# A change to a kernel

A Trainium2 kernel in raw Bass. Each change is traced through the code before it is run; then its result is given, and at the end why.

## The inputs

From the reference program:

~~~python
kernel_name = 'mk_decoder_preln_d4_seqx_r8_5da453'
~~~

The reference program's inputs, by name, type and shape:

~~~text
x: float32 [32, 128, 128]
ctx_1024: float32 [32, 128, 128]
mask_BxS2_ik0: int32 [32, 128]
mask_BxSxS2_fk0: float32 [32, 128, 128]
L0_attn_in_proj_w: float32 [800, 128]
L0_attn_conv_w: float32 [512, 4]
L0_attn_conv_b: float32 [512]
L0_attn_dt_bias: float32 [32]
L0_attn_A_log: float32 [32]
L0_attn_D_skip: float32 [32]
L0_attn_norm_w: float32 [256]
L0_attn_out_proj_w: float32 [128, 256]
L0_attn_ln_w: float32 [128]
L0_attn_ln_b: float32 [128]
L0_xattn_Wq1: float32 [128, 512]
L0_xattn_Wk1: float32 [128, 512]
L0_xattn_Wv1: float32 [128, 512]
L0_xattn_Wk2: float32 [128, 512]
L0_xattn_Wv2: float32 [128, 512]
L0_xattn_Wo: float32 [512, 128]
L0_xattn_bo: float32 [128]
L0_ffn_gate_w: float32 [16, 128]
L0_ffn_gate_bias: float32 [16]
L0_ffn_Wg: float32 [16, 64, 128]
L0_ffn_Wu: float32 [16, 64, 128]
L0_ffn_Wd: float32 [16, 128, 64]
L0_ffn_Ws_g: float32 [128, 128]
L0_ffn_Ws_u: float32 [128, 128]
L0_ffn_Ws_d: float32 [128, 128]
L1_attn_Wc_down: float32 [128, 64]
L1_attn_Wq_up: float32 [64, 128]
L1_attn_Wkv_up: float32 [64, 16]
L1_attn_Wc_proj: float32 [128, 128]
L1_xattn_Wq: float32 [128, 128]
L1_xattn_bq: float32 [128]
L1_xattn_Wk: float32 [128, 128]
L1_xattn_bk: float32 [128]
L1_xattn_Wv: float32 [128, 128]
L1_xattn_bv: float32 [128]
L1_xattn_Wo: float32 [128, 128]
L1_xattn_bo: float32 [128]
L1_ffn_rw1: float32 [128, 128]
L1_ffn_rb1: float32 [128]
L1_ffn_rw2: float32 [128, 8]
L1_ffn_rb2: float32 [8]
L1_ffn_ew1: float32 [8, 128, 256]
L1_ffn_eb1: float32 [8, 256]
L1_ffn_ew2: float32 [8, 256, 128]
L1_ffn_eb2: float32 [8, 128]
L2_attn_wq: float32 [128, 128]
L2_attn_bq: float32 [128]
L2_attn_wk: float32 [128, 128]
L2_attn_bk: float32 [128]
L2_attn_wv: float32 [128, 128]
L2_attn_bv: float32 [128]
L2_xattn_wq: float32 [128, 128]
L2_xattn_wk: float32 [128, 128]
L2_xattn_wv: float32 [128, 128]
L2_xattn_fc_w: float32 [128, 128]
L2_xattn_fc_b: float32 [128]
L2_xattn_rel_table: float32 [511, 16]
L2_ffn_Wr: float32 [128, 8]
L2_ffn_Wu: float32 [7, 128, 512]
L2_ffn_Wg: float32 [7, 128, 512]
L2_ffn_Wd: float32 [7, 512, 128]
L2_ffn_Wu_s: float32 [128, 512]
L2_ffn_Wg_s: float32 [128, 512]
L2_ffn_Wd_s: float32 [512, 128]
L3_attn_key_param: float32 [1, 32, 128]
L3_attn_Wq: float32 [128, 128]
L3_attn_bq: float32 [128]
L3_attn_Wk: float32 [128, 128]
L3_attn_bk: float32 [128]
L3_attn_Wv: float32 [128, 128]
L3_attn_bv: float32 [128]
L3_attn_Wo: float32 [128, 128]
L3_attn_bo: float32 [128]
L3_xattn_Wout: float32 [128, 128]
L3_xattn_bout: float32 [128]
L3_ffn_weight_q: int8 [128, 128]
L3_ffn_weight_scale: float32 [128]
L3_ffn_bias: float32 [128]
~~~

## The kernel

This version passes the check below. Parts that the changes do not touch are left out, as marked.

~~~python
import concourse.bass as bass
import concourse.mybir as mybir
import numpy as np
from contextlib import ExitStack
F32 = mybir.dt.float32
BF16 = mybir.dt.bfloat16
ALU = mybir.AluOpType
ACT = mybir.ActivationFunctionType
AX = mybir.AxisListType
NB = 32
T = 128
D = 128
GROUP = 4
NG = NB // GROUP
BANK = 512
# ... lines 16 to 26 left out
    def sbuf(self, name, shape, dtype=F32):
        return self.ctx.enter_context(self.nc.sbuf_tensor(f"{self.name}_{name}", shape, dtype, side=self.side))
    def psum(self, name, shape, dtype=F32):
        return self.ctx.enter_context(self.nc.psum_tensor(f"{self.name}_{name}", shape, dtype))
    def sem(self, name):
        handle = self.nc.alloc_semaphore(f"{self.name}_{name}")
        self.sems.append(handle)
        return handle
# ... lines 35 to 40 left out
        self.eng, self.sem, self.n, self.base = eng, sem, 0, 0
    def then(self, ins):
        self.n += 1
        ins.then_inc(self.sem, 1)
        self.eng.wait_ge(self.sem, self.base + self.n)
def groups(eng, order, body, n=NG):
    body(0, True)
    if order is not None:
        per, order.n = order.n, 0
# ... lines 50 to 54 left out
def pipelined(eng, order, start, body, per=None):
    start()
    before = order.n if order is not None else 0
# ... lines 58 to 68 left out
        order.base, order.n = base + (NG // 2 - 1) * 2 * per, 0
    body(NG - 1, 1, True)
def bcast(ap, shape, axis):
    return ap.unsqueeze(axis).broadcast_to(shape)
def layernorm_stats(nc, dve, order, x, i, stats, moments, pad, count=GROUP):
    for u in range(count):
        last = nc.vector.bn_stats(stats[:, u, :], x[:, i * count + u, :])
# ... lines 76 to 78 left out
        last = nc.vector.bn_aggr(moments[:, u, :], stats[:, u, :])
# ... lines 80 to 86 left out
        last = nc.vector.tensor_scalar(h[:, u, :], x[:, i * count + u, :], moments[:, u, 0:1], rstd[:, u:u + 1],
                                       ALU.subtract, ALU.mult)
    return last
HEADS = 16
HD = D // HEADS
HALF = HEADS // 2
UNITS = 2 * GROUP
QUAD = 32
OWN = 4 * (4 * QUAD + HD)
def attention16_biased(nc, name, x, const, w, at, ctx_t):
    scale = float(HD) ** -0.5
    UNITS16 = 2 * NB
    with ExitStack() as ctx:
        L = Layer(nc, ctx, name, at.side)
# ... lines 101 to 106 left out
        q_t = L.sbuf("q_t", [D, 2, GROUP * T])
# ... lines 108 to 112 left out
        bias = L.sbuf("bias", [T, HEADS, T])
# ... lines 114 to 118 left out
        update = L.sbuf("update", [T, GROUP, D])
# ... lines 120 to 126 left out
        normed = L.sem("normed")
# ... lines 128 to 148 left out
        TURN_H, QUERIES, KEYS, VALUES, PROJECT = 1, 2, 3, 4, 6
# ... lines 150 to 167 left out
                        last = nc.tensor.transpose(p_misc[:, u * T:(u + 1) * T], h[:, u, :], const["ident"][:, :])
# ... lines 169 to 188 left out
                def scores(g):
                    s, half = divmod(g, 2)
                    j, u = divmod(s, GROUP)
                    pe.wait_ge(spread_ready, s + 1)
                    if g >= 2:
                        pe.wait_ge(taken, g - 1)
                    for k in range(2):
                        strip = slice(QUAD * (2 * half + k), QUAD * (2 * half + k + 1))
                        last = nc.tensor.matmul(p_score[g % 2][:, k, :, :], q_t[strip, j % 2, u * T:(u + 1) * T],
                                                spread[strip, s % 4, :, :], start=True, stop=True)
                    last.then_inc(scored, 1)
# ... lines 200 to 401 left out
def attention16_turned(nc, name, x, const, w, at, ctx_t=None, latent=False, causal=False, key_mask=False,
                       qkv_bias=False, out_bias=False):
    scale = float(HD) ** -0.5
    with ExitStack() as ctx:
        L = Layer(nc, ctx, name, at.side)
# ... lines 407 to 413 left out
        q_t = L.sbuf("q_t", [D, 2, GROUP * T])
# ... lines 415 to 427 left out
        update = L.sbuf("update", [T, GROUP, D])
        scaled_bq = L.sbuf("scaled_bq", [D, 1])
# ... lines 430 to 445 left out
        normed = L.sem("normed")
# ... lines 447 to 457 left out
        reduced = L.sem("reduced")
# ... lines 459 to 476 left out
        TURN_H, LATENT, QUERIES, KEYS, VALUES, PROJECT = 1, 2, 3, 4, 5, 7
        with nc.Block() as block:
# ... lines 479 to 497 left out
                        last = nc.tensor.transpose(p_misc[:, u * T:(u + 1) * T], h[:, u, :], const["ident"][:, :])
# ... lines 499 to 526 left out
                def scores(b):
                    q = b // GROUP % 2
                    pe.wait_ge(spread_k_ready, b + 1)
                    if b >= 1:
                        pe.wait_ge(top_t_ready, b)
                    if b >= 2:
                        pe.wait_ge(expd, 2 * b - 3)
                    for i in range(4):
                        out, row = score_buffer(b, i // 2)[:, i % 2, :, :], slice(QUAD * i, QUAD * i + 1)
                        if causal:
                            nc.tensor.matmul(out, ident_b[:, :], bcast(causal_b[:, :], [T, 4, T], 1), start=True, stop=False)
                        if key_mask:
                            nc.tensor.matmul(out, ones_b[row, :], bcast(mask_f[row, q, tokens(b)], [1, 4, T], 1),
                                             start=True, stop=False)
                    for i in range(4):
                        nc.tensor.matmul(score_buffer(b, i // 2)[:, i % 2, :, :], q_t[strip_of(i), q, tokens(b)],
                                         spread_k[strip_of(i), b % 2, :, :], start=not masks, stop=True).then_inc(scored, 1)
# ... lines 544 to 616 left out
            def _(act):
# ... lines 618 to 641 left out
                def exponentials(b):
                    if b >= 2:
                        act.wait_ge(weighed, b - 1)
                    for half in range(2):
                        act.wait_ge(shifted, 4 * b + 2 * half + 2)
                        bias = {"bias": mask_col[:, b:b + 1]} if key_mask else {}
# ... lines 648 to 719 left out
                    nc.vector.tensor_copy(ident_b[:, :], const["ident"][:, :])
# ... lines 721 to 788 left out
def attention8(nc, name, x, const, w, at, ctx_t):
    HEADS8, HD8, KEYS, BLOCKS = 8, 64, 2 * T, 4
    PER = 3 * BLOCKS
    with ExitStack() as ctx:
        L = Layer(nc, ctx, name, at.side)
# ... lines 794 to 800 left out
        q_t = L.sbuf("q_t", [T, 2, BLOCKS, GROUP * T])
        keys = L.sbuf("keys", [T, 2, BLOCKS, GROUP, KEYS])
# ... lines 803 to 809 left out
        update = L.sbuf("update", [T, D])
# ... lines 811 to 818 left out
        normed = L.sem("normed")
# ... lines 820 to 859 left out
        with nc.Block() as block:
# ... lines 861 to 869 left out
            def _(pe):
# ... lines 871 to 880 left out
                        last = nc.tensor.transpose(out[:, u * T:(u + 1) * T], h[:, u, :], const["ident"][:, :])
# ... lines 882 to 896 left out
                def scores(g):
                    s, half = divmod(g, 2)
                    j, u = divmod(s, GROUP)
                    pe.wait_ge(evicted, slot["qk", j, 5 + 6 * half] + 1)
                    if g >= 2:
                        pe.wait_ge(expd, g - 1)
                    for b in (2 * half, 2 * half + 1):
                        for odd in range(2):
                            rows = slice(HD8 * odd, HD8 * (odd + 1))
                            last = nc.tensor.matmul(p_score[g % 2][:, odd, b % 2 * KEYS:(b % 2 + 1) * KEYS],
                                                    q_t[rows, j % 2, b, u * T:(u + 1) * T], keys[rows, j % 2, b, u, :],
                                                    start=True, stop=True)
                    last.then_inc(scored, 1)
# ... lines 910 to 1114 left out
def experts(nc, name, x, const, w, at, kind):
# ... lines 1116 to 1121 left out
    PAIRS, ROWS = NG // 2, 2 * GROUP
# ... lines 1123 to 1126 left out
    with ExitStack() as ctx:
        L = Layer(nc, ctx, name, at.side)
# ... lines 1129 to 1164 left out
        normed = L.sem("normed")
# ... lines 1166 to 1195 left out
        with nc.Block() as block:
# ... lines 1197 to 1200 left out
            def _(pe):
# ... lines 1202 to 1208 left out
                        last = nc.tensor.transpose(p_misc[:, u * T:(u + 1) * T], h[:, g % 2, u, :], const["ident"][:, :])
# ... lines 1210 to 1216 left out
                def route_logits(j):
# ... lines 1218 to 1220 left out
                    for n in range(2):
                        source = h_t[:, (2 * j + n) % 4, :] if gated else r1[:, n, :]
                        for u in range(GROUP):
                            row = n * GROUP + u
# ... lines 1225 to 1227 left out
                def turn_weights(g):
# ... lines 1229 to 1233 left out
                    for u in range(GROUP):
                        row = g % 2 * GROUP + u
# ... lines 1236 to 1320 left out
            def _(act):
# ... lines 1322 to 1354 left out
                for k in range(NS):
# ... lines 1356 to 1359 left out
                    bias = {} if gated else {"bias": w["eb1"][:, k % steps:k % steps + 1]}
# ... lines 1361 to 1380 left out
            def _(dve):
# ... lines 1382 to 1388 left out
                flat = lambda t: t[:, :, :].rearrange("p u g -> p (u g)")
# ... lines 1390 to 1551 left out
def experts_attention(nc, name, x, const, w, at):
# ... lines 1553 to 1556 left out
    PAIRS, ROWS = NG // 2, 2 * GROUP
    NS = NG * steps
    when = dict(out_before=1, turn=(2, 4), r1=(6, 8), logits=10, route=(12, 14, 16, 19), out=18, weights=(23, 25))
    scale = float(D) ** -0.5
    BASE = [2 * steps * (g // 2) + (when["out"] + 1, 2 * steps + when["out_before"] + 1)[g % 2] for g in range(NG)]
    END = BASE[NG - 1] + 15
    def group_at(k, off):
        return BASE.index(k - off) if k - off in BASE else None
    with ExitStack() as ctx:
        L = Layer(nc, ctx, name, at.side)
# ... lines 1567 to 1601 left out
        q_t = L.sbuf("q_t", [D, GROUP * T])
# ... lines 1603 to 1611 left out
        normed = L.sem("normed")
# ... lines 1613 to 1652 left out
        with nc.Block() as block:
# ... lines 1654 to 1657 left out
            def _(pe):
# ... lines 1659 to 1665 left out
                        last = nc.tensor.transpose(p_misc[:, u * T:(u + 1) * T], h[:, g % 2, u, :], const["ident"][:, :])
# ... lines 1667 to 1673 left out
                def route_logits(j):
                    pe.wait_ge(h_t_ready, 2 * j + 2)
                    pe.wait_ge(r1_ready, 2 * j + 2)
                    for n in range(2):
                        source = r1[:, n, :]
                        for u in range(GROUP):
                            row = n * GROUP + u
# ... lines 1681 to 1683 left out
                def turn_weights(g):
# ... lines 1685 to 1689 left out
                    for u in range(GROUP):
                        row = g % 2 * GROUP + u
# ... lines 1692 to 1729 left out
                        last = nc.tensor.transpose(p_att[0][:, u * T:(u + 1) * T], a_h[:, u, :], const["ident"][:, :])
# ... lines 1731 to 1751 left out
                        last = nc.tensor.transpose(p_att[1][:, u * T:(u + 1) * T], probs[:, u, :], const["ident"][:, :])
# ... lines 1753 to 1820 left out
            def _(act):
# ... lines 1822 to 1843 left out
                def att_copy_queries_keys(g):
# ... lines 1845 to 1847 left out
                    nc.scalar.activation(k_t[:, :], p_att[0][:, :], ACT.Identity, bias=w["bk"][:, 0:1]).then_inc(k_ready, 1)
                def att_exponent(g):
                    act.wait_ge(shifted, g + 1)
                    nc.scalar.activation(probs[:, :, :], probs[:, :, :], ACT.Exp, scale=scale).then_inc(expd, 1)
# ... lines 1852 to 1870 left out
                for k in range(NS):
# ... lines 1872 to 1875 left out
                    nc.scalar.activation(act_out[:, k % 4, :], p_gate[k % 2][:, :], ACT.Silu,
                                         bias=w["eb1"][:, k % steps:k % steps + 1]).then_inc(acted, 1)
# ... lines 1878 to 1899 left out
            def _(dve):
# ... lines 1901 to 1906 left out
                def route_top(j, part):
                    if part == 0:
# ... lines 1909 to 1913 left out
                        nc.vector.tensor_tensor(left[:, :, :], raw[:, :, :], bcast(best[:, :, 0], [T, ROWS, n_exp], 2),
                                                ALU.subtract).then_inc(logits_read, 1)
# ... lines 1916 to 1948 left out
                def norm_apply(g):
                    dve.wait_ge(rstd_ready, g + 1)
                    layernorm_apply(nc, x, g, moments[:, g % 2, :, :], rstd[:, g % 2, :], h[:, g % 2, :, :])\
                        .then_inc(normed, 1)
                def add_h(g):
                    dve.wait_ge(normed, g + 1)
# ... lines 1955 to 1974 left out
                def att_shift(g):
                    dve.wait_ge(scored, g + 1)
                    order.then(nc.vector.tensor_reduce(top[:, :], by_token(p_att[0][:, :]), AX.X, ALU.max))
                    nc.vector.tensor_tensor(probs[:, :, :], by_token(p_att[0][:, :]), bcast(top[:, :], [T, GROUP, T], 2),
                                            ALU.subtract).then_inc(shifted, 1)
# ... lines 1980 to 2061 left out
def experts_routed(nc, name, x, const, w, at):
# ... lines 2063 to 2066 left out
    ROWS = TILES * T + NB * T
# ... lines 2068 to 2072 left out
    with ExitStack() as ctx:
        L = Layer(nc, ctx, name, at.side)
# ... lines 2075 to 2124 left out
        normed = L.sem("normed")
# ... lines 2126 to 2155 left out
        with nc.Block() as block:
# ... lines 2157 to 2176 left out
            def _(pe):
                pe.wait_ge(at.loaded, at.count)
                pe.wait_ge(setup, 2)
                def turn_h(j):
                    pe.wait_ge(normed, j + 1)
# ... lines 2182 to 2184 left out
                        last = nc.tensor.transpose(p_turn[j % 2][:, u * T:(u + 1) * T], h[:, j * GROUP + u, :], const["ident"][:, :])
# ... lines 2186 to 2222 left out
                        last = nc.tensor.transpose(p_turn[1][:, u * T:(u + 1) * T], out_t[:, u * T:(u + 1) * T], const["ident"][:, :])
# ... lines 2224 to 2242 left out
                def turn_tile(t):
# ... lines 2244 to 2248 left out
                    nc.tensor.transpose(p_turn[0][:, 0:T], tile_h[:, t % LOADS, :], const["ident"][:, :]).then_inc(tile_turned, 1)
# ... lines 2250 to 2345 left out
            def _(dve):
# ... lines 2347 to 2349 left out
                nc.vector.tensor_copy(before_b[:, :], w["before"][:, :])
# ... lines 2351 to 2358 left out
                def norm_apply(j):
                    dve.wait_ge(rstd_ready, j + 1)
                    layernorm_apply(nc, x, j, moments[:, j, :, :], rstd[:, j, :], h[:, j * GROUP:(j + 1) * GROUP, :])\
                        .then_inc(normed, 1)
# ... lines 2363 to 2490 left out
def state_space(nc, name, x, const, w, at):
    NH, P8, NC = 32, 8, 4
    QH = 8
    QUAD = 32
# ... lines 2495 to 2497 left out
    TAPS = 4
    TILE = 64
    with ExitStack() as ctx:
        L = Layer(nc, ctx, name, at.side)
# ... lines 2502 to 2535 left out
        ones = L.sbuf("ones", [T, 2])
# ... lines 2537 to 2545 left out
        normed = L.sem("normed")
# ... lines 2547 to 2585 left out
        def group_at(g, step):
            i, off = divmod(g - step, NU)
            return i if off == 0 and 0 <= i < NG else None
# ... lines 2589 to 2592 left out
        with nc.Block() as block:
# ... lines 2594 to 2597 left out
            def _(pe):
# ... lines 2599 to 2603 left out
                def turn_h(k):
                    pe.wait_ge(normed, k + 1)
                    out = ring(slot_of(TURNED, k))
                    for u in range(GROUP):
                        last = nc.tensor.transpose(out[:, 0, u * T:(u + 1) * T], h[:, u, :], const["ident"][:, :])
# ... lines 2609 to 2732 left out
            def _(act):
# ... lines 2734 to 2739 left out
                def norm_apply(k):
# ... lines 2741 to 2744 left out
                    for u in range(GROUP):
                        last = nc.scalar.activation(h[:, u, :], x[:, k * GROUP + u, :], ACT.Identity, bias=offset[:, u:u + 1],
                                                    scale=rstd[:, u:u + 1])
                    last.then_inc(normed, 1)
                def apply_output(i):
                    act.wait_ge(o_offset_ready, i + 1)
                    for u in range(GROUP):
                        last = nc.scalar.activation(o[:, u, :], o[:, u, :], ACT.Identity, bias=o_offset[:, u:u + 1],
                                                    scale=o_rstd[:, u:u + 1])
                    last.then_inc(o_ready, 1)
                def pad_block(k, c):
# ... lines 2756 to 2761 left out
                    nc.scalar.activation(conv[:, k % 2, c, :, :], source, ACT.Identity, bias=w["conv_b"][:, c:c + 1],
                                         scale=w["conv_w"][:, c, TAPS - 1:TAPS]).then_inc(evicted, 1)
                def time_exp(k):
                    act.wait_ge(dt_in, k + 1)
                    nc.scalar.activation(dt_raw[:, :, :], dt_raw[:, :, :], ACT.Exp, scale=-1.0).then_inc(dt_exp, 1)
# ... lines 2767 to 2810 left out
            def _(dve):
# ... lines 2812 to 2823 left out
                        nc.vector.tensor_scalar(skip[:, b, :], const["ident"][:, :], w["d_skip"][:, b:b + 1], None, ALU.mult)
# ... lines 2825 to 2832 left out
                def norm_offset(k):
                    dve.wait_ge(rstd_ready, k + 1)
                    if k >= 1:
                        dve.wait_ge(normed, k)
# ... lines 2837 to 2954 left out
            def _(pool):
# ... lines 2956 to 2958 left out
                def add_h(k):
                    pool.wait_ge(normed, k + 1)
# ... lines 2961 to 2978 left out
                def norm_scale(k):
                    if k >= 1:
                        pool.wait_ge(normed, k)
# ... lines 2982 to 3014 left out
def sparse_cross_quantized(nc, name, x, const, w, at, aps):
    S = 32
    ROWS = GROUP * HEADS
    LI = 16
    MAGIC = 12582912.0
    scale = float(HD) ** -0.5
    cross_scale = 1.0 / 32.0
    with ExitStack() as ctx:
        L = Layer(nc, ctx, name, at.side)
        stats = [L.sbuf(f"stats{n}", [T, GROUP, 6]) for n in range(3)]
        moments = [L.sbuf(f"moments{n}", [T, GROUP, 2]) for n in range(3)]
        pad = [L.sbuf(f"pad{n}", [T, 1]) for n in range(3)]
# ... lines 3027 to 3033 stand in the diff
        keys = L.sbuf("keys", [D, HEADS, S])
# ... lines 3035 to 3042 stand in the diff
        offset = [L.sbuf(f"offset{n}", [T, GROUP]) for n in range(3)]
        a_t = L.sbuf("a_t", [T, 4, GROUP * T])
        o_of = L.sbuf("o_of", [T, 4, LI, S])
# ... lines 3046 to 3055 left out
        ones = L.sbuf("ones", [1, T])
# ... lines 3057 to 3063 left out
        p_hq = L.psum("p_hq", [T, BANK])
        p_out = L.psum("p_out", [T, GROUP, D])
        p_s = [L.psum(f"p_s{n}", [T, BANK]) for n in range(4)]
        p_cross = L.psum("p_cross", [T, BANK])
        p_quant = L.psum("p_quant", [T, BANK])
# ... lines 3069 to 3071 left out
        normed = [L.sem(f"normed{n}") for n in range(3)]
        h_turned = [L.sem(f"h_turned{n}") for n in range(2)]
        h_t_ready = [L.sem(f"h_t_ready{n}") for n in range(2)]
        proj = L.sem("proj")
# ... lines 3076 to 3082 stand in the diff
        turned_out = L.sem("turned_out")
        weighed = L.sem("weighed")
# ... lines 3085 to 3089 left out
        kv_ready = L.sem("kv_ready")
        stepped = L.sem("stepped")
        kept = L.sem("kept")
# ... lines 3093 to 3113 left out
        quant_scaled = L.sem("quant_scaled")
        wq_ready = L.sem("wq_ready")
        added = L.sem("added")
        dve_order = L.sem("dve_order")
        SPARSE, CROSS, QUANT = 0, 1, 2
# ... lines 3119 to 3133 stand in the diff
                return blocks[:, :, 0:p], blocks[:, :, p:2 * p]
            inner = blocks[:, :, k:2 * p - k].rearrange("p b (m e) -> p b m e", e=2 * k)
            return inner[:, :, :, 0:k], inner[:, :, :, k:2 * k]
        def ends(t, p, k):
            return bass.AP(t.tensor, t.offset, [t.ap[0], [2 * p, ROWS * S // (2 * p)], [2 * p - k, 2], [1, k]])
# ... lines 3139 to 3141 left out
        with nc.Block() as block:
# ... lines 3143 to 3164 left out
            def _(pe):
                pe.wait_ge(at.loaded, at.count)
                nc.tensor.matmul(p_hq[:, 0:S], w["wk"][:, :], w["key_t"][:, :], start=True, stop=True)\
                    .then_inc(kv_done, 1)
                pe.wait_ge(kv_ready, 2)
                nc.tensor.matmul(p_hq[:, 0:D], k_rep[:, :, :], w["wv"][:, :], start=True, stop=True).then_inc(kv_done, 1)
# ... lines 3171 to 3176 stand in the diff
                def queries(k):
                    pe.wait_ge(h_t_ready[SPARSE], k + 1)
                    nc.tensor.matmul(p_hq[:, :], w["wq"][:, :], h_t[SPARSE][:, :], start=True, stop=True).then_inc(proj, 1)
                strip = lambda b: slice(32 * b, 32 * b + 32)
# ... lines 3181 to 3198 stand in the diff
                            .then_inc(turned, 1)
                def weigh(k, b):
                    pe.wait_ge(turned_out, 4 * k + b + 1)
                    nc.tensor.matmul(p_s[b][:, :], vals_of[:, b, :], a_t[:, b, :], start=True, stop=True).then_inc(weighed, 1)
# ... lines 3203 to 3214 left out
                        last = nc.tensor.transpose(p_out[:, u, :], y_t[:, u * T:(u + 1) * T], const["ident"][:, :])
                    last.then_inc(out_done, 1)
                def cross_turn_h(k):
                    pe.wait_ge(normed[CROSS], k + 1)
# ... lines 3219 to 3221 left out
                        last = nc.tensor.transpose(p_cross[:, u * T:(u + 1) * T], h[CROSS][:, u, :], const["ident"][:, :])
# ... lines 3223 to 3233 left out
                        last = nc.tensor.transpose(p_cross[:, u * T:(u + 1) * T], probs[:, u, :], const["ident"][:, :])
# ... lines 3235 to 3245 left out
                        last = nc.tensor.transpose(p_cross[:, u * T:(u + 1) * T], att[:, u, :], const["ident"][:, :])
                    last.then_inc(att_turned, 1)
                def cross_output(k):
                    pe.wait_ge(att_t_ready, k + 1)
                    nc.tensor.matmul(p_cross[:, :], ones[:, :], bcast(w["cross_bo"][0:1, :], [1, GROUP, D], 1), start=True, stop=False)
                    for u in range(GROUP):
                        last = nc.tensor.matmul(p_cross[:, u * D:(u + 1) * D], att_t[:, u * T:(u + 1) * T],
                                                w["cross_wo"][:, :], start=False, stop=(u == GROUP - 1))
# ... lines 3254 to 3259 stand in the diff
                        last = nc.tensor.transpose(p_quant[:, u * T:(u + 1) * T], q[:, u, :], const["ident"][:, :])
                    last.then_inc(q_turned, 1)
                def product(k):
# ... lines 3263 to 3265 left out
                    for u in range(GROUP):
                        last = nc.tensor.matmul(p_quant[:, u * D:(u + 1) * D], q8_t[:, u * T:(u + 1) * T], wq8[:, :],
# ... lines 3268 to 3290 stand in the diff
                        cross_scores(k)
                    if (k := group_at(g, IN_CROSS + 7)) is not None:
                        cross_transposes(k)
                    if (k := group_at(g, IN_CROSS + 8)) is not None:
                        cross_values(k)
                    if (k := group_at(g, IN_CROSS + 9)) is not None:
                        turn_att(k)
                    if (k := group_at(g, IN_CROSS + 10)) is not None:
                        cross_output(k)
                    if (k := group_at(g, IN_QUANT + 6)) is not None:
# ... lines 3301 to 3306 stand in the diff
                def norm_apply(layer, k):
                    act.wait_ge(offset_ready[layer], k + 1)
                    if k >= 1:
                        act.wait_ge(rounded if layer == QUANT else h_turned[layer], k)
                    for u in range(GROUP):
# ... lines 3312 to 3317 stand in the diff
                def clip_turned(k, b):
                    act.wait_ge(turned, 4 * k + b + 1)
                    nc.scalar.activation(a_t[:, b, :], p_s[b][:, :], ACT.Relu).then_inc(turned_out, 1)
                def copy_weighed(k, b):
                    act.wait_ge(weighed, 4 * k + b + 1)
                    nc.scalar.copy(o_of[:, b, :, :].rearrange("p l t -> p t l"),
                                   p_s[b][:, :].rearrange("p (t l) -> p t l", l=LI)).then_inc(o_of_ready, 1)
                def copy_projected(k, hb):
                    act.wait_ge(projected, 4 * k + hb + 1)
                    nc.scalar.activation(
                        y_t[:, :].rearrange("p (u b q o) -> p b u q o", u=GROUP, b=4, q=4)[:, :, :, hb, :],
                        p_s[hb][:, 0:T].rearrange("p (b u o) -> p b u o", b=4, u=GROUP),
                        ACT.Identity, bias=w["bo"][:, 0:1]).then_inc(y_t_ready, 1)
                def copy_h(k):
                    act.wait_ge(h_turned[SPARSE], k + 1)
# ... lines 3333 to 3339 stand in the diff
                    nc.scalar.copy(z[:, u * HEADS:(u + 1) * HEADS, :], p_s[u][:, :]).then_inc(z_ready, 1)
                def keep_ends(k, n):
                    m = KEEPS.index(n)
                    half, gap = STEPS[n]
                    src, dst = step_buffers(k, n)
# ... lines 3345 to 3350 stand in the diff
                    nc.scalar.copy(h_t[CROSS][:, :], p_cross[:, :]).then_inc(h_t_ready[CROSS], 1)
                def exponent(k):
# ... lines 3353 to 3355 left out
                    for u in range(GROUP):
                        last = nc.scalar.activation(probs[:, u, :], p_cross[:, u * T:(u + 1) * T], ACT.Exp, bias=minus_top[:, u:u + 1],
                                                    scale=cross_scale, accum_out=total[:, u:u + 1])
# ... lines 3359 to 3373 left out
                def magnitude(k):
                    act.wait_ge(normed[QUANT], k + 1)
                    nc.scalar.activation(mag[:, :, :], h[QUANT][:, :, :], ACT.Abs).then_inc(mag_ready, 1)
                def copy_quant(k):
                    act.wait_ge(q_turned, k + 1)
                    nc.scalar.copy(q8_t[:, :], p_quant[:, :]).then_inc(q8_t_ready, 1)
                def scale_output(k):
# ... lines 3381 to 3383 left out
                    for u in range(GROUP):
                        last = nc.scalar.activation(out8[:, u, :], p_quant[:, u * D:(u + 1) * D], ACT.Copy, scale=scale8[:, u:u + 1])
                    last.then_inc(quant_scaled, 1)
                for g in range(FIRST, END):
# ... lines 3388 to 3401 stand in the diff
                    if (k := group_at(g, BEFORE + 4)) is not None:
                        copy_h(k)
                    if (k := group_at(g, BEFORE + 5)) is not None:
                        copy_queries(k)
                    for u in range(GROUP):
                        if (k := group_at(g, BEFORE + 6 + u // 2)) is not None:
# ... lines 3408 to 3424 left out
                    if (k := group_at(g, IN_QUANT + 7)) is not None:
                        copy_quant(k)
                    if (k := group_at(g, IN_QUANT + 8)) is not None:
                        scale_output(k)
            @block.vector
            def _(dve):
                order = Order(dve, dve_order)
                def norm_stats(layer, k):
                    layernorm_stats(nc, dve, order, x, k, stats[layer], moments[layer], pad[layer]).then_inc(stats_ready[layer], 1)
                def norm_offset(layer, k):
                    dve.wait_ge(rstd_ready[layer], k + 1)
                    nc.vector.scalar_tensor_tensor(offset[layer][:, :], moments[layer][:, :, 0], -1.0, rstd[layer][:, :],
                                                   ALU.mult, ALU.mult).then_inc(offset_ready[layer], 1)
# ... lines 3438 to 3447 stand in the diff
                    nc.vector.tensor_tensor(keys[:, :, :], bcast(k_t[:, :], [D, HEADS, S], 1),
                                            bcast(const["head_of"][:, :], [D, HEADS, S], 2), ALU.mult)
                    order.then(nc.vector.memset(vals_of[:, :, :], 0.0))
                    dve.wait_ge(kv_done, 2)
                    order.then(nc.vector.tensor_tensor(vals[:, :], p_hq[:, 0:D], w["bv"][:, :], ALU.add))
                    nc.vector.memset(minus_tau[:, :, :, :].rearrange("p u b i -> p (u b i)"), 0.0)
                    for b in range(4):
                        rows = slice(32 * b, 32 * b + 32)
                        nc.vector.tensor_copy(spread[rows, :, :], bcast(const["ident"][rows, 32 * b:32 * b + 4], [32, 4, S], 2))
# ... lines 3457 to 3461 left out
                    last.then_inc(kv_ready, 1)
                def sort(k, n):
                    if n == 0:
# ... lines 3465 to 3470 stand in the diff
                    nc.vector.tensor_tensor(da, a, b, ALU.max)
                    last = nc.vector.tensor_tensor(db, a, b, ALU.min)
# ... lines 3473 to 3492 stand in the diff
                def cross_top(k):
                    dve.wait_ge(cross_scored, k + 1)
                    order.then(nc.vector.tensor_reduce(minus_top[:, :], by_token(p_cross[:, :]), AX.X, ALU.max, negate=True))
# ... lines 3496 to 3518 left out
                def quant_add(k):
                    dve.wait_ge(quant_scaled, k + 1)
# ... lines 3521 to 3525 left out
                for g in range(FIRST, END):
# ... lines 3527 to 3539 stand in the diff
                    if g == FIRST:
# ... lines 3541 to 3543 left out
                    if (k := group_at(g, BEFORE + 2)) is not None:
# ... lines 3545 to 3566 left out
            def _(pool):
                def norm_scale(layer, k):
                    layernorm_rstd(nc, pool, stats_ready[layer], k, const["minus_half"], moments[layer], rstd[layer])\
                        .then_inc(rstd_ready[layer], 1)
# ... lines 3571 to 3596 left out
TABLE = [
# ... lines 3598 to 3625 left out
    (8, "wo", "l3a_wo", 0, False),
    (8, "bq", "l3a_bq", 0, False),
# ... lines 3628 to 3634 stand in the diff
    (1, "wv1", "L0_xattn_Wv1", 0, False),
# ... lines 3636 to 3693 left out
def lay_out(a):
# ... lines 3695 to 3777 left out
    o["mam_less"] = o["mam_less"].reshape(T, 2)
    o["l3a_key"] = c(a["L3_attn_key_param"][0].T)
    for n in "qkv":
        o[f"L3_attn_W{n}"] = a[f"L3_attn_W{n}"]
    by_slot = np.pad(a["L3_attn_Wo"].reshape(16, HD, D).transpose(1, 0, 2), ((0, 32 - HD), (0, 0), (0, 0)))
# ... lines 3783 to 3789 stand in the diff
def claim(nc, aps, ctx, layer, side, const):
    tiles, jobs = {}, []
    for of, key, name, parts, wide in TABLE:
        if of != layer:
# ... lines 3794 to 3813 left out
        const = {}
# ... lines 3815 to 3864 left out
~~~

## The check

Each version is built for the chip and then run in the instruction-level simulator with its race detector on. The run must end, and the outputs must be finite and agree with the reference within bounds. A version can fail by a data race, a semaphore race, a deadlock, NaN or inf, wrong values, a read of memory that it has not written, or a refusal by the build. The simulator fills memory that was never written with NaN and refuses most reads of bytes that still belong to an earlier tile.

## Change 1, to the kernel above

~~~diff
--- before.py
+++ after.py
@@ -3027,7 +3027,7 @@
         rstd = [L.sbuf(f"rstd{n}", [T, GROUP]) for n in range(3)]
         h = [L.sbuf(f"h{n}", [T, GROUP, D]) for n in range(3)]
         h_t = [L.sbuf(f"h_t{n}", [D, GROUP * T]) for n in range(2)]
-        q_t = L.sbuf("q_t", [D, 2, GROUP * T])
+        q_t = L.sbuf("q_t", [D, 3, GROUP * T])
         scaled_bq = L.sbuf("scaled_bq", [D, 1])
         k_t = L.sbuf("k_t", [D, S])
         k_rep = L.sbuf("k_rep", [D, 4, S])
@@ -3035,8 +3035,8 @@
         vals = L.sbuf("vals", [T, D])
         vals_of = L.sbuf("vals_of", [T, 4, T])
         z = L.sbuf("z", [T, ROWS, S])
-        srt = [L.sbuf(f"srt{n}", [T, ROWS, S]) for n in range(2)]
-        starts = L.sbuf("starts", [T, ROWS, S])
+        srt = [L.sbuf(f"srt{n}", [T, ROWS, S]) for n in range(3)]
+        ranked_t = L.sbuf("ranked_t", [T, GROUP, GROUP * T])
         minus_tau = L.sbuf("minus_tau", [T, GROUP, 4, S])
         tau_t = L.sbuf("tau_t", [T, GROUP * T])
         spread = L.sbuf("spread", [T, 4, S])
@@ -3076,7 +3076,11 @@
         q_ready = L.sem("q_ready")
         scored = L.sem("scored")
         z_ready = L.sem("z_ready")
-        tau_ready = L.sem("tau_ready")
+        sorted_ready = L.sem("sorted_ready")
+        ranked_turned = L.sem("ranked_turned")
+        ranked_t_ready = L.sem("ranked_t_ready")
+        averaged = L.sem("averaged")
+        reduced = L.sem("reduced")
         tau_turned = L.sem("tau_turned")
         tau_t_ready = L.sem("tau_t_ready")
         turned = L.sem("turned")
@@ -3119,15 +3123,15 @@
         STEPS = [(p, k) for p in (1, 2, 4, 8, 16) for k in (16, 8, 4, 2, 1) if k <= p]
         KEEPS = [n for n, (p, k) in enumerate(STEPS) if k < p]
         SORTED = len(STEPS)
-        SCAN, INVERSE, TAU = SORTED, SORTED + 1, SORTED + 2
-        PERIOD = TAU + 1
-        BEFORE, BEHIND, IN_CROSS, IN_QUANT = -12, TAU + 1, TAU + 13, TAU + 25
+        PERIOD = SORTED
+        BEFORE, BEHIND, IN_CROSS, IN_QUANT = -16, SORTED + 7, SORTED + 16, SORTED + 32
         FIRST, END = BEFORE, (NG - 1) * PERIOD + IN_QUANT + 10
         def group_at(g, step):
             k, off = divmod(g - step, PERIOD)
             return k if off == 0 and 0 <= k < NG else None
         def step_buffers(k, n):
-            return (srt[(n - 1) % 2][:, :, :] if n else z[:, :, :]), srt[n % 2][:, :, :]
+            m = SORTED * k + n
+            return (srt[(m - 1) % 3][:, :, :] if n else z[:, :, :]), srt[m % 3][:, :, :]
         def pairs(t, p, k):
             blocks = t.rearrange("p r s -> p (r s)").rearrange("p (b e) -> p b e", e=2 * p)
             if k == p:
@@ -3171,6 +3175,8 @@
                 pe.wait_ge(kv_ready, 3)
                 def turn_h(k):
                     pe.wait_ge(normed[SPARSE], k + 1)
+                    if k >= 2:
+                        pe.wait_ge(ranked_t_ready, 4 * (k - 2) + 3)
                     for u in range(GROUP):
                         last = nc.tensor.transpose(p_hq[:, u * T:(u + 1) * T], h[SPARSE][:, u, :], const["ident"][:, :])
                     last.then_inc(h_turned[SPARSE], 1)
@@ -3181,18 +3187,40 @@
                 def scores(k):
                     pe.wait_ge(q_ready, k + 1)
                     for u in range(GROUP):
-                        nc.tensor.matmul(p_s[u][:, :], q_t[:, k % 2, u * T:(u + 1) * T], keys[:, :, :], start=True, stop=True)\
+                        nc.tensor.matmul(p_s[u][:, :], q_t[:, k % 3, u * T:(u + 1) * T], keys[:, :, :], start=True, stop=True)\
                             .then_inc(scored, 1)
+                def turn_ranked(k, u):
+                    if u == 0:
+                        pe.wait_ge(sorted_ready, k + 1)
+                        pe.wait_ge(kept, len(KEEPS) * (k + 1))
+                    if u == 1 and k >= 3:
+                        pe.wait_ge(quant_scaled, k - 2)
+                    if u >= 2:
+                        pe.wait_ge(ranked_t_ready, 4 * k + u - 1)
+                    ranked = step_buffers(k, SORTED - 1)[1]
+                    for b in range(4):
+                        row = u * HEADS + 4 * b
+                        last = nc.tensor.transpose((p_hq, p_quant)[u % 2][:, b * T:(b + 1) * T], ranked[:, row:row + 4, :],
+                                                   const["ident"][:, :])
+                    last.then_inc(ranked_turned, 1)
+                def averages(k, u):
+                    pe.wait_ge(ranked_t_ready, 4 * (k + 1))
+                    if u >= 1:
+                        pe.wait_ge(reduced, 4 * k + u)
+                    for b in range(4):
+                        last = nc.tensor.matmul(p_quant[:, b * T:(b + 1) * T], ranked_t[:, u, b * T:(b + 1) * T],
+                                                w["mean_of"][:, :], start=True, stop=True)
+                    last.then_inc(averaged, 1)
                 def turn_tau(k):
-                    pe.wait_ge(tau_ready, k + 1)
+                    pe.wait_ge(reduced, 4 * (k + 1))
                     for u in range(GROUP):
                         last = nc.tensor.transpose(p_out[:, u, :], minus_tau[:, u, :, :], const["ident"][:, :])
                     last.then_inc(tau_turned, 1)
                 def turned_scores(k):
                     pe.wait_ge(tau_t_ready, k + 1)
-                    pe.wait_ge(z_ready, GROUP * min(k + 2, NG))
+                    pe.wait_ge(z_ready, GROUP * min(k + 3, NG))
                     for b in range(4):
-                        nc.tensor.matmul(p_s[b][:, :], keys[strip(b), 4 * b:4 * b + 4, :], q_t[strip(b), k % 2, :],
+                        nc.tensor.matmul(p_s[b][:, :], keys[strip(b), 4 * b:4 * b + 4, :], q_t[strip(b), k % 3, :],
                                          start=True, stop=False)
                     for b in range(4):
                         nc.tensor.matmul(p_s[b][:, :], spread[strip(b), :, :], tau_t[strip(b), :], start=False, stop=True)\
@@ -3254,6 +3282,7 @@
                     last.then_inc(cross_out, 1)
                 def turn_quant(k):
                     pe.wait_ge(rounded, k + 1)
+                    pe.wait_ge(reduced, 4 * min(k + 3, NG))
                     if k >= 1:
                         pe.wait_ge(quant_scaled, k)
                     for u in range(GROUP):
@@ -3268,23 +3297,26 @@
                                                 start=True, stop=True)
                     last.then_inc(quant_out, 1)
                 for g in range(FIRST, END):
+                    for u in range(GROUP):
+                        if (k := group_at(g, SORTED + u // 2)) is not None:
+                            turn_ranked(k, u)
+                        if (k := group_at(g, SORTED + 2 + u)) is not None:
+                            averages(k, u)
                     if (k := group_at(g, BEHIND)) is not None:
                         turn_tau(k)
                     if (k := group_at(g, BEHIND + 1)) is not None:
                         turned_scores(k)
                     for b in range(4):
-                        if (k := group_at(g, BEHIND + 3 + b)) is not None:
+                        if (k := group_at(g, BEHIND + 3 + b // 2)) is not None:
                             weigh(k, b)
-                    if (k := group_at(g, BEHIND + 8)) is not None:
+                    if (k := group_at(g, BEHIND + 6)) is not None:
                         project(k)
-                    if (k := group_at(g, BEHIND + 10)) is not None:
+                    if (k := group_at(g, BEHIND + 7)) is not None:
                         turn_out(k)
                     if (k := group_at(g, BEFORE + 3)) is not None:
                         turn_h(k)
                     if (k := group_at(g, BEFORE + 4)) is not None:
                         queries(k)
-                    if (k := group_at(g, BEFORE + 5)) is not None:
-                        scores(k)
                     if (k := group_at(g, IN_CROSS + 3)) is not None:
                         cross_turn_h(k)
                     if (k := group_at(g, IN_CROSS + 4)) is not None:
@@ -3301,6 +3333,8 @@
                         turn_quant(k)
                     if (k := group_at(g, IN_QUANT + 7)) is not None:
                         product(k)
+                    if (k := group_at(g, BEFORE + 5)) is not None:
+                        scores(k)
             @block.scalar
             def _(act):
                 act.wait_ge(kv_ready, 3)
@@ -3312,6 +3346,10 @@
                         last = nc.scalar.activation(h[layer][:, u, :], x[:, k * GROUP + u, :], ACT.Identity,
                                                     bias=offset[layer][:, u:u + 1], scale=rstd[layer][:, u:u + 1])
                     last.then_inc(normed[layer], 1)
+                def copy_ranked(k, u):
+                    act.wait_ge(ranked_turned, 4 * k + u + 1)
+                    nc.scalar.activation(ranked_t[:, u, :], (p_hq, p_quant)[u % 2][:, :], ACT.Identity, bias=w["minus_first"][:, 0:1])\
+                        .then_inc(ranked_t_ready, 1)
                 def copy_tau(k):
                     act.wait_ge(tau_turned, k + 1)
                     nc.scalar.copy(tau_t[:, :], p_out[:, :, :]).then_inc(tau_t_ready, 1)
@@ -3333,7 +3371,7 @@
                     nc.scalar.copy(h_t[SPARSE][:, :], p_hq[:, :]).then_inc(h_t_ready[SPARSE], 1)
                 def copy_queries(k):
                     act.wait_ge(proj, k + 1)
-                    nc.scalar.activation(q_t[:, k % 2, :], p_hq[:, :], ACT.Identity, bias=scaled_bq[:, 0:1], scale=scale)\
+                    nc.scalar.activation(q_t[:, k % 3, :], p_hq[:, :], ACT.Identity, bias=scaled_bq[:, 0:1], scale=scale)\
                         .then_inc(q_ready, 1)
                 def copy_scores(k, u):
                     act.wait_ge(scored, GROUP * k + u + 1)
@@ -3345,6 +3383,8 @@
                     act.wait_ge(stepped, len(KEEPS) * k + m + 1)
                     if m >= 1:
                         act.wait_ge(kept, len(KEEPS) * k + m)
+                    elif k >= 1:
+                        act.wait_ge(ranked_turned, 4 * k)
                     nc.scalar.copy(ends(dst, half, gap), ends(src, half, gap)).then_inc(kept, 1)
                 def cross_copy_h(k):
                     act.wait_ge(h_turned[CROSS], k + 1)
@@ -3388,14 +3428,17 @@
                     for n in KEEPS:
                         if (k := group_at(g, n)) is not None:
                             keep_ends(k, n)
+                    for u in range(GROUP):
+                        if (k := group_at(g, SORTED + u // 2)) is not None:
+                            copy_ranked(k, u)
                     if (k := group_at(g, BEHIND + 1)) is not None:
                         copy_tau(k)
                     for b in range(4):
                         if (k := group_at(g, BEHIND + 2 + b // 2)) is not None:
                             clip_turned(k, b)
-                        if (k := group_at(g, BEHIND + 4 + b)) is not None:
+                        if (k := group_at(g, BEHIND + 4 + b // 2)) is not None:
                             copy_weighed(k, b)
-                        if (k := group_at(g, BEHIND + 9 + b // 2)) is not None:
+                        if (k := group_at(g, BEHIND + 7)) is not None:
                             copy_projected(k, b)
                     if (k := group_at(g, BEFORE + 3)) is not None:
                         norm_apply(SPARSE, k)
@@ -3438,10 +3481,7 @@
                 def constants():
                     dve.wait_ge(at.loaded, at.count)
                     nc.vector.tensor_scalar(scaled_bq[:, :], w["bq"][:, :], scale, None, ALU.mult)
-                    nc.vector.memset(ones[:, :], 1.0)
-                    nc.vector.memset(starts[:, :, :], 1.0).then_inc(kv_ready, 1)
-                    dve.wait_ge(kv_ready, 1)
-                    nc.vector.memset(starts[:, :, 0:1], 0.0)
+                    nc.vector.memset(ones[:, :], 1.0).then_inc(kv_ready, 1)
                     dve.wait_ge(kv_done, 1)
                     order.then(nc.vector.tensor_scalar(k_t[:, :], p_hq[:, 0:S], w["bk"][:, 0:1], None, ALU.add))
                     nc.vector.tensor_copy(k_rep[:, :, :], bcast(k_t[:, :], [D, 4, S], 1)).then_inc(kv_ready, 1)
@@ -3465,6 +3505,10 @@
                         dve.wait_ge(z_ready, GROUP * (k + 1))
                     half, gap = STEPS[n]
                     src, dst = step_buffers(k, n)
+                    if n == 1 and k >= 1:
+                        dve.wait_ge(kept, len(KEEPS) * k)
+                    if n == 2 and k >= 1:
+                        dve.wait_ge(ranked_turned, 4 * k)
                     if n - 1 in KEEPS:
                         dve.wait_ge(kept, len(KEEPS) * k + KEEPS.index(n - 1) + 1)
                     (a, b), (da, db) = pairs(src, half, gap), pairs(dst, half, gap)
@@ -3473,20 +3517,14 @@
                     if n + 1 in KEEPS:
                         last.then_inc(stepped, 1)
                         dve.wait_ge(stepped, len(KEEPS) * k + KEEPS.index(n + 1) + 1)
+                    elif n == SORTED - 1:
+                        last.then_inc(sorted_ready, 1)
                     else:
                         order.then(last)
-                flat = lambda t: t.rearrange("p r s -> p (r s)")
-                sums, ranked = step_buffers(0, SORTED - 1)
-                def scan(k):
-                    dve.wait_ge(kept, len(KEEPS) * (k + 1))
-                    order.then(nc.vector.tensor_tensor_scan(flat(sums), flat(starts[:, :, :]), flat(ranked), 0.0, ALU.mult, ALU.add))
-                def inverse():
-                    order.then(nc.vector.scalar_tensor_tensor(ranked, sums, 1.0, bcast(w["inv"][:, :], [T, ROWS, S], 1),
-                                                              ALU.subtract, ALU.mult))
-                def threshold(k):
-                    nc.vector.tensor_reduce(minus_tau[:, :, :, 0:4].rearrange("p u b i -> p (u b) i"),
-                                            ranked.rearrange("p (n i) e -> p n i e", i=4), AX.X, ALU.max, negate=True).then_inc(tau_ready, 1)
-                    dve.wait_ge(tau_ready, k + 1)
+                def threshold(k, u):
+                    dve.wait_ge(averaged, 4 * k + u + 1)
+                    nc.vector.tensor_reduce(minus_tau[:, u, :, 0:4], p_quant[:, :].rearrange("p (b i e) -> p b i e", b=4, i=4),
+                                            AX.X, ALU.max, negate=True).then_inc(reduced, 1)
                 def add_output(k):
                     dve.wait_ge(out_done, k + 1)
                     order.then(nc.vector.tensor_tensor(rows_of(k), rows_of(k), p_out[:, :, :], ALU.add))
@@ -3527,13 +3565,10 @@
                     for n in range(SORTED):
                         if (k := group_at(g, n)) is not None:
                             sort(k, n)
-                    if (k := group_at(g, SCAN)) is not None:
-                        scan(k)
-                    if (k := group_at(g, INVERSE)) is not None:
-                        inverse()
-                    if (k := group_at(g, TAU)) is not None:
-                        threshold(k)
-                    if (k := group_at(g, BEHIND + 11)) is not None:
+                    for u in range(GROUP):
+                        if (k := group_at(g, SORTED + 3 + u)) is not None:
+                            threshold(k, u)
+                    if (k := group_at(g, BEHIND + 8)) is not None:
                         add_output(k)
                     if (k := group_at(g, BEFORE)) is not None:
                         norm_stats(SPARSE, k)
@@ -3628,7 +3663,8 @@
     (8, "bk", "l3a_bk", 0, False),
     (8, "bv", "l3a_bv", T, True),
     (8, "bo", "l3a_bo", 0, False),
-    (8, "inv", "l3a_inv", T, True),
+    (8, "mean_of", "mean_of", 0, False),
+    (8, "minus_first", "minus_first", 0, False),
     (1, "wq", "L0_xattn_Wq1", 0, False),
     (1, "wk1", "L0_xattn_Wk1", 0, False),
     (1, "wk2", "L0_xattn_Wk2", 0, False),
@@ -3783,7 +3819,9 @@
     o["l3a_wo"] = c(np.tile(by_slot, (4, 1, 1)))
     o["l3a_bq"], o["l3a_bk"] = a["L3_attn_bq"].reshape(D, 1), a["L3_attn_bk"].reshape(D, 1)
     o["l3a_bv"], o["l3a_bo"] = a["L3_attn_bv"].reshape(1, D), a["L3_attn_bo"].reshape(D, 1)
-    o["l3a_inv"] = (1.0 / np.arange(1, 33)).astype(np.float32).reshape(1, 32)
+    rank = np.arange(T) % 32
+    o["mean_of"] = c(np.where((rank[:, None] <= rank) & (np.arange(T)[:, None] // 32 == np.arange(T) // 32), 1.0 / (rank + 1.0), 0.0).astype(np.float32))
+    o["minus_first"] = c(np.where(rank[:, None] == 0, -1.0, 0.0).astype(np.float32))
     return o
 ORDER = tuple(range(9))
 CONST = ("ident", "minus_half", "head_of", "slot_of", "falling4", "falling8", "falling16")
~~~

### Trace

1. Hunks in order.
 - SBUF: `q_t` 2→3 slots, `srt` 2→3 buffers, `starts` out, `ranked_t` in.
 - Semaphores: `tau_ready` out; `sorted_ready`, `ranked_turned`, `ranked_t_ready`, `averaged`, `reduced` in.
 - Schedule: `PERIOD` 18→15, `BEFORE` -12→-16, BEHIND 22, IN_CROSS 31, IN_QUANT 47; `step_buffers` modulo 3.
 - PE: `turn_h` gains a wait; `q_t` uses k % 3; `turn_ranked` and `averages` use `p_hq` and `p_quant`; `turn_tau`, `turned_scores` and `turn_quant` change waits; loop offsets change and `scores` moves last.
 - ACT: `copy_ranked`, a new wait in `keep_ends`, new offsets.
 - DVE: `starts` memsets out; two waits in `sort`; scan and inverse out; `threshold(k, u)` reads `p_quant`.
 - Host: `inv` out; `mean_of` and `minus_first` in.

2. Constants. STEPS has 1+2+3+4+5 = 15 entries, so SORTED = 15. KEEPS is 2,4,5,7,8,9,11,12,13,14, ten entries. Since 15 % 3 = 0, step n writes `srt[n % 3]` in every group and the result lies in `srt[2]`.

3. Does the next group overwrite a buffer still in use? Step 0 writes `srt[0]`; its last ACT reader, keep 13, was awaited by step 14. Step 1 writes `srt[1]`, read by keep 14, and waits `kept` 10k. Step 2 and keep 2 write `srt[2]` and both wait `ranked_turned` 4k, which all four transposes of group k-1 reach. For k=1 that is 4; for k=7 it is 28. Closed.

4. `p_hq`. `turn_ranked(k,0)` stands at g=15k+15 and waits `kept` 10(k+1). ACT issued `copy_queries(k+1)` at 15k+4, before keep 14, and the Trainium skill's PSUM page makes the ScalarE queue strict FIFO. u=2 waits `ranked_t_ready` 4k+1. `turn_h(k+2)` at 15k+17 waits 4k+3, the copy of u=2. Closed.

5. `p_quant`. u=1 of group k waits `quant_scaled` k-2, the quant work of group k-3 (g=15k+8 to 15k+10). u=3 waits 4k+2. `averages(k,0)` waits 4k+4, later ones `reduced` 4k+u. `turn_quant(j)` waits `reduced` 4·min(j+3,8): j=0 needs 12, reached at g=51 before g=53; j=7 needs 32. The four `start=True` matmuls of one average use separate columns and none accumulates later. Closed.

6. `p_s` and `q_t`. `scores(j+2)` is at 15j+19, its copies at 15j+20 and 15j+21, and `turned_scores(j)` at 15j+23 waits z_ready 4·min(j+3,8). `scores(j+3)` at 15j+34 waits `q_ready`, incremented on ACT after `copy_projected(j)` at 15j+29. `q_t` slot k%3 was last read by `turned_scores(k-3)` at 15k-22, before `queries(k)` on PE. Closed.

7. `p_out` and `minus_tau`. `turn_tau(k+1)` waits `reduced` 4(k+2), incremented on DVE at 15k+36, after `add_output(k)` at 15k+30. `threshold(k+1,u)` waits on an average that PE issues after `turn_tau(k)`. Closed.

8. Values. The transpose puts (head, rank) on partitions; `minus_first` adds -1 at rank 0; `mean_of` gives (sum of the first r+1, minus 1)/(r+1) inside one head. The maximum, negated, is the old `minus_tau`. Bias [128,1] and the fp32 reduce out of PSUM are legal. `kv_ready` still counts 1 (`ones`), 2 (`k_rep`), 3 (`last`).

9. Deadlock? `averages(k,u)` at 17+u waits for `threshold(k,u-1)` at 17+u, whose own wait is only for the previous average. `sort(k+1,2)` at 15k+17 needs PE work from 15k+16. No cycle appears.

10. The prologue moved too. Each `rstd[layer]` has one buffer. Its writer is Pool, `layernorm_rstd(nc, pool, stats_ready[layer], k, ..., rstd[layer])`, which receives only `stats_ready` to wait on. Its readers are DVE `norm_offset` and ACT `norm_apply` (`scale=rstd[layer][:, u:u + 1]`). What keeps Pool's write for group k+1 behind ACT's read for group k? Only the DVE, if it has waited on ACT before `norm_stats(k+1)`.

11. Middle trip, k=3 to 4, SPARSE. `norm_apply(3)` is at g=32 and `norm_stats(4)` at g=44. At g=44 the DVE first runs `sort(2,14)`, which waits for keep 13 from ACT's g=43. The read of g=32 is ordered. Closed for k≥1.

12. First trip. `norm_stats(SPARSE,0)` is at g=-16, `norm_offset(0)` at -14, ACT `norm_apply(0)` at -13. `norm_stats(SPARSE,1)` is at BEFORE+15 = -1. `sort(0,0)`, the first DVE instruction with a wait on ACT (`z_ready` 4), is at g=0, after it. Before the change the numbers were -12+18 = 6, behind `sort(0,0)` to `sort(0,6)`, so that wait stood in front.

13. Does any other DVE wait before g=-1 cover it? `constants` waits `at.loaded` and `kv_done` from PE; it cannot depend on ACT, since ACT opens with `act.wait_ge(kv_ready, 3)`. `norm_offset(0)` waits `rstd_ready` from Pool. `threshold`, `add_output` and the cross and quant parts start at g=18 or later. Thus stats_ready[SPARSE] = 2 can arrive while `norm_apply(0)` still reads `rstd[0]`. Pool's second rstd write then has no order against those four activations.

14. Could Pool itself wait on ACT? `norm_scale` is printed whole and holds no such wait, unlike the one in `state_space`, which has `pool.wait_ge(normed, k)`. The helper gets no ACT semaphore. The rest of the Pool loop is left out; the printed lines give no order. `offset` is safe: `norm_offset(1)` at g=1 follows `sort(0,0)`.

15. Weighing: the new PSUM sharing and the `srt` ring close by explicit waits. The remaining fault is group 1's `rstd[0]` write on Pool against group 0's read on ACT, because BEFORE = -16 lies more than one PERIOD ahead of the first sort. A race detector should report it before values matter. The residual doubt is the unprinted Pool lines.

Verdict before the run: it fails with a data race (chance of passing: 27 in 100).

### Result

The version failed with a data race.

~~~text
RaceCondition: Single-core race (core 0)
WRITE(l9_rstd0) without proper synchronization with prior op READ(l9_rstd0) which is Activation instruction #2262, but this WRITE is only synchronized with Activation instructions through #2261.
Prior Instruction I-32135 : ACT Activation wait:S[l9_offset_ready0]>=1 out=[dt.float32@l9_h0_set:[[512, 128], [1, 128]]] in=[dt.float32@x_res_set:[[4096, 128], [1, 128]], dt.float32@l9_offset0_set:[[4, 128], [1, 1]], dt.float32@l9_rstd0_set:[[4, 128], [1, 1]], 0] func=ActivationFunctionType.Identity 
Current Instruction I-34266 :  PL TensorTensor wait:S[l9_stats_ready0]>=2 out=[dt.float32@l9_rstd0_set:[[4, 128], [1, 4]]] in=[dt.float32@l9_moments0_set+1:[[8, 128], [2, 4]], dt.float32@const_minus_half_set:[[8, 128], [1, 4]]] op=AluOpType.pow  update:S[l9_rstd_ready0]++1
~~~

## Trying a fix

Steps 12 to 14 found it. `l9_rstd0` is `rstd[SPARSE]`: the Pool write waiting `l9_stats_ready0` >= 2 is group 1's, and unordered Activation #2262, waiting `l9_offset_ready0` >= 1, is group 0's. A repair needs an ACT-to-Pool order; waiting on `normed` in `norm_scale` guards every layer's writer.

~~~diff
--- before.py
+++ after.py
@@ -3602,4 +3602,6 @@
             def _(pool):
                 def norm_scale(layer, k):
+                    if k >= 1:
+                        pool.wait_ge(normed[layer], k)
                     layernorm_rstd(nc, pool, stats_ready[layer], k, const["minus_half"], moments[layer], rstd[layer])\
                         .then_inc(rstd_ready[layer], 1)
~~~

`normed[layer]` reaches k only after the four activations of group k-1, so Pool's next write follows every read. The next increment needs `offset_ready`, which needs this Pool result, so the count cannot run ahead. The awaited work stands about one PERIOD earlier, and a deadlock is improbable. The remaining risk is a second race that this one hid, in the new `p_quant` sharing or the left-out lines. Chance of passing: 84 in 100.

The patched version passed the check.

The pass confirms the race on `rstd` is gone and that the Pool wait does not deadlock the simulated run; the patched version was not run on a chip. The patch cures the fault at the writer. For SPARSE from group 2 on, the wait repeats the order that step 11 found through the DVE. For CROSS and QUANT, which no message named, it may also repeat an order already present. A wait on `normed` before `norm_stats` on the DVE is another place.

## Why change 1 failed

The rule comes from the message: a write must be synchronized with the prior read of the same bytes, and an order that ends one activation short of it is not enough. In the printed code Pool waits only on `stats_ready`, so before the change the DVE had to have waited on ACT first. `norm_stats(SPARSE, 1)` then stood at 6, behind the `z_ready` wait of `sort(0, 0)`.

The Trainium skill's page "Trainium Architecture — The Big Picture" calls the engines independent and unsynchronized access to the same memory a real hazard. On a chip, part of group 0 could be scaled with group 1's rstd (not run).

The trace in hindsight. Steps 12 and 13 decided it, and they hold on recounting: -16+15 = -1 lies before g=0, and nothing printed on the DVE waits for ACT earlier. Step 14 rested on the left-out Pool loop and the unprinted body of `layernorm_rstd`; the message settles that no ordering wait was there. Step 13 took the start of the cross and quant parts partly from unprinted calls, and step 8 the third `kv_ready` increment from a loop not fully shown. The trace named no second fault; the patched version's pass fits its closures of the `srt` ring and the shared PSUM banks in the simulator.

To carry over. When a software-pipelined loop's start offset or period changes, recount the first reuse of every buffer, and check that the cross-engine wait which ordered it, here a sort step's `z_ready` wait, still comes before the next write, or that another order takes its place.
